# A change to a kernel

A Trainium2 kernel in Tile for eight cores. Each change is traced through the code before it is run; then its result is given, and at the end why.

## The inputs

From the reference program:

~~~python
kernel_name = 'mk_adaln_d1_jaxref_r8_edb1f9'
~~~

The reference program's inputs, by name, type and shape, before any split over the cores:

~~~text
L0_attn_x: bfloat16 [1, 2048, 256]
L0_attn_A_log: bfloat16 [256, 16]
L0_attn_D_param: bfloat16 [256]
L0_attn_x_proj_w: bfloat16 [160, 256]
L0_attn_dt_proj_w: bfloat16 [256, 128]
L0_attn_dt_proj_b: bfloat16 [256]
L0_ffn_gate_w: bfloat16 [704, 256]
L0_ffn_up_w: bfloat16 [704, 256]
L0_ffn_down_w: bfloat16 [256, 704]
L0_ffn_gate_s: bfloat16 [704]
L0_ffn_up_s: bfloat16 [704]
L0_ffn_down_s: bfloat16 [256]
L0_c: bfloat16 [1, 256]
L0_wmod: bfloat16 [256, 1536]
~~~

## The kernel

This version passes the check below.

~~~python
import numpy as np
import concourse.bass as bass
import concourse.tile as tile
from concourse import mybir
from concourse.libnrt import ArmIdentity
from concourse.replica_groups import get_dma_mask_from_physical
DT = mybir.dt
ALU = mybir.AluOpType
AF = mybir.ActivationFunctionType
AX = mybir.AxisListType
F32, BF = DT.float32, DT.bfloat16
NR = 88
EIGHT = ("core_a", "core_b", "hbm")
ALL = [list(range(8))]
def input_shard_spec():
    return {"L0_attn_x": (None, EIGHT, None), "L0_ffn_gate_w": (EIGHT, None), "L0_ffn_up_w": (EIGHT, None),
            "L0_ffn_down_w": (EIGHT, None), "L0_ffn_gate_s": (EIGHT,), "L0_ffn_up_s": (EIGHT,), "L0_ffn_down_s": (EIGHT,)}
def kernel(tc, ins, outs):
    nc = tc.nc
    V, S, P, T, Y = nc.vector, nc.scalar, nc.gpsimd, nc.tensor, nc.sync
    out = outs[0]
    x = ins["L0_attn_x"][0]
    mask_tab = nc.inline_tensor(np.tril(np.ones((8, 8), np.float32), -1), name="mask_tab")
    pid = nc.sync.partition_id()
    with tc.sbuf_pool(name="sb", bufs=1) as sb, tc.psum_pool(name="ps", bufs=1) as ps, \
            tc.tile_pool(name="dr", bufs=1, space=bass.MemoryType.DRAM) as dr:
        def t(shape, dt, name):
            return sb.tile(shape, dt, name=name)
        everyS = t([128, 8, 2], F32, "everyS")
        everyH = [t([128, 8, 16], F32, "everyH%d" % h) for h in range(2)]
        full = [t([128, 8, 256], BF, "full%d" % j) for j in range(2)]
        everyW = t([128, 8, 576], BF, "everyW")
        shared = [everyW[:], everyS[:], everyH[0][:], everyH[1][:], full[0][:], full[1][:]]
        eng = mybir.EngineType
        with tc.manual_schedule(engines={eng.PE, eng.DVE, eng.Activation, eng.Pool, eng.SP}):
            xt = t([128, 2, 256], BF, "xt")
            wmod = t([128, 2, 1536], BF, "wmod")
            ccol = t([128, 2], BF, "ccol")
            dtw = t([128, 2, 128], BF, "dtw")
            xpw = t([128, 256], BF, "xpw")
            bcw = t([32, 256], BF, "bcw")
            alog = t([128, 2, 16], BF, "alog")
            dtb = t([1, 256], BF, "dtb")
            dpar = t([128, 2], BF, "dpar")
            mask = t([128, 8], F32, "mask")
            sc = t([NR, 2], BF, "sc")
            dns = t([32, 1], BF, "dns")
            wn = t([NR, 2, 256], BF, "wn")
            dwn = t([32, 8, 96], BF, "dwn")
            wmg = t([128, 2, 128], BF, "wmg")
            sendW = t([128, 576], BF, "sendW")
            ident = t([128, 128], BF, "ident")
            zeros = t([128, 512], BF, "zeros")
            ones = t([1, 256], BF, "ones")
            mhalf = t([128, 2], F32, "mhalf")
            onec = t([128, 1], F32, "onec")
            epsc = t([128, 1], F32, "epsc")
            Sp = t([128, 2, 9], F32, "Sp")
            apr = [t([128, 16, 128], F32, "apr%d" % h) for h in range(2)]
            hs = [t([128, 16, 128], BF, "hs%d" % h) for h in range(2)]
            E = [t([128, 16, 130], BF, "E%d" % h) for h in range(2)]
            wa = [t([128, 16, 128], BF, "wa%d" % h) for h in range(2)]
            qq = [t([128, 16, 128], BF, "qq%d" % h) for h in range(2)]
            ae = [t([128, 16, 128], BF, "ae%d" % h) for h in range(2)]
            G = [t([128, 16, 128], BF, "G%d" % h) for h in range(2)]
            ch = [[t([128, 16, 128], BF, "ch%d%d" % (h, j)) for j in range(2)] for h in range(2)]
            ec1 = t([128, 16, 128], BF, "ec1")
            ec0 = [t([128, 8, 128], BF, "ec0%d" % q) for q in range(2)]
            ch10 = [t([128, 8, 128], BF, "ch10%d" % q) for q in range(2)]
            sendH = [t([128, 16], F32, "sendH%d" % h) for h in range(2)]
            hc = [t([128, 16], F32, "hc%d" % h) for h in range(2)]
            hw = [t([128, 16, 8], F32, "hw%d" % h) for h in range(2)]
            dH = t([128, 16, 128], BF, "dH")
            Eh = t([128, 16, 128], BF, "Eh")
            u = t([128, 16, 130], BF, "u")
            W = t([128, 2, 16, 8], F32, "W")
            py = [ps.tile([128, 256], F32, name="py%d" % j, tag="py%d" % j, bufs=1) for j in range(2)]
            def pa():
                return ps.tile([128, 512], F32, name="pa", tag="pa", bufs=3)
            def pb():
                return ps.tile([128, 512], F32, name="pb", tag="pb", bufs=2)
            def pm():
                return ps.tile([128, 512], F32, name="pm", tag="pm", bufs=1)
            def fl(ap):
                return ap.rearrange("p a b -> p (a b)")
            def diag(out_ap, col, n):
                P.affine_select(out=out_ap, in_=col.unsqueeze(2).to_broadcast([128, n, 128]), compare_op=ALU.is_equal,
                                fill=0.0, base=0, pattern=[[0, n], [-1, 128]], channel_multiplier=1)
            V.memset(wmg[:], 0.0)
            V.memset(dwn[:, :, 88:96], 0.0)
            wmv = ins["L0_wmod"].rearrange("(k p) n -> p k n", p=128)
            Y.dma_start(out=xt[:], in_=x.rearrange("(p two) d -> p two d", two=2))
            S.dma_start(out=dtw[:], in_=ins["L0_attn_dt_proj_w"].rearrange("(k p) r -> p k r", p=128))
            P.dma_start(out=alog[:], in_=ins["L0_attn_A_log"].rearrange("(k p) n -> p k n", p=128))
            Y.dma_start(out=ccol[:], in_=ins["L0_c"].rearrange("o (k p) -> p (o k)", p=128))
            Y.dma_start(out=xpw[:], in_=ins["L0_attn_x_proj_w"][0:128, :])
            Y.dma_start(out=wmod[:, :, 0:512], in_=wmv[:, :, 0:512])
            Y.dma_start(out=bcw[:], in_=ins["L0_attn_x_proj_w"][128:160, :])
            Y.dma_start(out=dtb[:], in_=ins["L0_attn_dt_proj_b"][:].unsqueeze(0))
            Y.dma_start(out=wmod[:, :, 512:768], in_=wmv[:, :, 512:768])
            for j, nm in enumerate(("gate", "up")):
                Y.dma_start(out=sc[:, j:j + 1], in_=ins["L0_ffn_%s_s" % nm].rearrange("(p o) -> p o", o=1))
            Y.dma_start(out=wmod[:, :, 768:1280], in_=wmv[:, :, 768:1280])
            Y.dma_start(out=dpar[:], in_=ins["L0_attn_D_param"].rearrange("(k p) -> p k", p=128))
            Y.dma_start(out=dns[:], in_=ins["L0_ffn_down_s"].rearrange("(p o) -> p o", o=1))
            Y.dma_start(out=mask[:], in_=mask_tab[bass.ds(pid, 1), :].to_broadcast([128, 8]))
            V.memset(ident[:], 0.0)
            V.memset(zeros[:], 0.0)
            V.memset(mhalf[:], -0.5)
            V.memset(onec[:], 1.0)
            V.memset(epsc[:], 1e-5)
            V.memset(Sp[:], 0.0)
            V.memset(ones[:], 1.0)
            S.preload_act_table_set("natural_log_exp_and_others")
            P.affine_select(out=ident[:], in_=ident[:], compare_op=ALU.not_equal, fill=1.0, base=0,
                            pattern=[[-1, 128]], channel_multiplier=1)
            pidp = nc.gpsimd.partition_id()
            P.dma_start(out=wmg[:, :, 0:32], in_=wmv[:, :, bass.ds(pidp * 32 + 1280, 32)])
            def warm(*sizes):
                p = pm()
                for n in sizes:
                    T.matmul(p[:, 0:n], zeros[:, 0:128], zeros[:, 0:n], start=True, stop=True)
            for j in range(2):
                T.matmul(py[j][:], zeros[:, 0:128], zeros[:, 0:256], start=True, stop=False, skip_group_check=True)
            warm(512, 512, 512, 448)
            st = t([128, 2, 6], F32, "st")
            mv = t([128, 2, 2], F32, "mv")
            ve = t([128, 2], F32, "ve")
            rs = t([128, 2], F32, "rs")
            xn = t([128, 2, 256], BF, "xn")
            sg = t([128, 2], F32, "sg")
            cs = t([128, 2], BF, "cs")
            mod = t([128, 6, 2], F32, "mod")
            Ap = t([128, 2, 16], BF, "Ap")
            dA = [t([128, 16, 128], BF, "dA%d" % h) for h in range(2)]
            def modul(ms, p):
                for i, m in enumerate(ms):
                    for h in range(2):
                        for k in range(2):
                            c0 = m * 256 + h * 128
                            T.matmul(p[:, i * 2 + h:i * 2 + h + 1], wmg[:, k, :] if m == 5 else wmod[:, k, c0:c0 + 128], cs[:, k:k + 1],
                                     start=(k == 0), stop=(k == 1))
                return p
            def modev(p, lo, hi, c):
                V.tensor_copy(out=mod[:, lo:hi, :].rearrange("p a b -> p (a b)"), in_=p[:, lo * 2:hi * 2])
                V.tensor_scalar(out=mod[:, c, :], in0=mod[:, c, :], scalar1=1.0, scalar2=None, op0=ALU.add)
            for j in range(2):
                V.bn_stats(out=st[:, j, :], in_=xt[:, j, :])
            for j in range(2):
                V.bn_aggr(out=mv[:, j, :], in_=st[:, j, :])
            dtwT = t([128, 256], BF, "dtwT")
            dg = t([128, 3, 128], BF, "dg")
            pw = ps.tile([128, 2, 128], BF, name="pw", tag="pb", bufs=2)
            for k in range(2):
                T.transpose(pw[:, k, :], dtw[:, k, :], ident[:])
            S.activation(out=sg[:], in_=ccol[:], func=AF.Exp, scale=-1.0)
            S.copy(out=dtwT[:], in_=fl(pw[:]))
            warm(512, 320)
            V.tensor_scalar(out=sg[:], in0=sg[:], scalar1=1.0, scalar2=None, op0=ALU.add)
            S.activation(out=ve[:], in_=mv[:, :, 1], func=AF.Ln, bias=epsc[:])
            V.reciprocal(out=sg[:], in_=sg[:])
            S.activation(out=rs[:], in_=ve[:], func=AF.Exp, scale=-0.5)
            V.tensor_tensor(out=cs[:], in0=sg[:], in1=ccol[:], op=ALU.mult)
            S.activation(out=Ap[:], in_=alog[:], func=AF.Exp)
            diag(dA[0][:], Ap[:, 0, :], 16)
            diag(dA[1][:, 0:4, :], Ap[:, 1, 0:4], 4)
            for j in range(2):
                V.tensor_scalar(out=xn[:, j, :], in0=xt[:, j, :], scalar1=mv[:, j, 0:1], scalar2=rs[:, j:j + 1], op0=ALU.subtract, op1=ALU.mult)
            w2 = t([128, 2, 256], BF, "w2")
            pq = pb()
            for k in range(2):
                T.matmul(pq[:, k * 256:(k + 1) * 256], xpw[:, k * 128:(k + 1) * 128], dtwT[:], start=True, stop=True)
            S.copy(out=fl(w2[:]), in_=pq[:])
            modev(modul((0, 1), pa()), 0, 2, 1)
            S.preload_act_table(AF.Softplus)
            wbc = t([128, 2, 32], BF, "wbc")
            dx = t([128, 2, 256], BF, "dx")
            dxt = t([128, 2, 256], BF, "dxt")
            dsum = t([128, 2, 128], BF, "dsum")
            Sb = t([128, 2, 128], BF, "Sb")
            sendS = t([128, 2], F32, "sendS")
            cbm = t([128, 16], F32, "cbm")
            cb = t([128, 1], F32, "cb")
            dcb = t([128, 128], BF, "dcb")
            dD = t([128, 2, 128], BF, "dD")
            gt = t([128, 2, 2], F32, "gt")
            gm = t([128, 2, 2], F32, "gm")
            dsf = t([32, 1], F32, "dsf")
            ddn = t([32, 32], BF, "ddn")
            z = t([128, 2, 128], BF, "z")
            dga = t([128, 2, 128], BF, "dga")
            mga = t([128, 2, 8], F32, "mga")
            dpg = t([128, 2], F32, "dpg")
            dsc = t([NR, 2, 96], BF, "dsc")
            Sm = t([128, 2, 8], F32, "Sm")
            px = ps.tile([128, 2, 256], BF, name="px", tag="pa", bufs=3)
            for j in range(2):
                for h in range(2):
                    T.transpose(px[:, h, j * 128:(j + 1) * 128], xn[:, j, h * 128:(h + 1) * 128], ident[:])
            pw2 = ps.tile([128, 2, 32], BF, name="pw2", tag="pa", bufs=3)
            for k in range(2):
                T.transpose(pw2[:, k, :], bcw[:, k * 128:(k + 1) * 128], ident[0:32, 0:32])
            pd = pb()
            for h in range(2):
                T.matmul(pd[:, h * 256:(h + 1) * 256], dtb[:, h * 128:(h + 1) * 128], ones[:], start=(h == 0), stop=False, skip_group_check=True)
            pgt = ps.tile([128, 2, 2], F32, name="pgt", tag="pa", bufs=3)
            modul((2, 5), fl(pgt[:]))
            hT = t([128, 2, 256], BF, "hT")
            for h in range(2):
                V.tensor_scalar(out=hT[:, h, :], in0=px[:, h, :], scalar1=mod[:, 1, h:h + 1], scalar2=mod[:, 0, h:h + 1],
                                op0=ALU.mult, op1=ALU.add)
            V.tensor_copy(out=wbc[:], in_=pw2[:])
            V.tensor_scalar(out=gt[:], in0=pgt[:], scalar1=0.0, scalar2=2.0, op0=ALU.is_ge, op1=ALU.mult)
            V.tensor_copy(out=gm[:], in_=pgt[:])
            V.tensor_scalar(out=dsc[:, 0, :], in0=ident[0:NR, 0:96], scalar1=sc[:, 0:1], scalar2=None, op0=ALU.mult)
            V.scalar_tensor_tensor(out=gm[:], in0=gm[:], scalar=-1.0, in1=gm[:], op0=ALU.mult, op1=ALU.max)
            V.tensor_scalar(out=dsc[:, 1, :], in0=ident[0:NR, 0:96], scalar1=sc[:, 1:2], scalar2=None, op0=ALU.mult)
            for k in range(2):
                for h in range(2):
                    T.matmul(pd[:, h * 256:(h + 1) * 256], w2[:, k, h * 128:(h + 1) * 128], hT[:, k, :], start=False, stop=(k == 1), skip_group_check=True)
            pbt = pm()
            for j in range(2):
                for k in range(2):
                    T.matmul(pbt[:, j * 32:(j + 1) * 32], hT[:, k, j * 128:(j + 1) * 128], wbc[:, k, :],
                             start=(k == 0), stop=(k == 1))
            bct = t([128, 2, 32], BF, "bct")
            pcc = pb()
            for k in range(2):
                T.matmul(pcc[0:16, 0:256], wbc[:, k, 16:32], hT[:, k, :], start=(k == 0), stop=(k == 1))
            V.tensor_copy(out=fl(bct[:]), in_=pbt[:, 0:64])
            V.tensor_scalar(out=gm[:], in0=gm[:], scalar1=0.25, scalar2=None, op0=ALU.max)
            warm(512, 512)
            V.tensor_tensor(out=cbm[:], in0=bct[:, 0, 0:16], in1=bct[:, 0, 16:32], op=ALU.mult)
            dl = t([128, 2, 256], BF, "dl")
            S.activation(out=fl(dl[:]), in_=pd[:], func=AF.Softplus)
            S.preload_act_table(AF.Exp)
            cc16 = t([16, 256], BF, "cc16")
            M = [t([128, 16, 128], BF, "M%d" % j) for j in range(2)]
            for q, j in ((0, 1), (0, 0)):
                diag(M[j][:, q * 8:q * 8 + 8, :], bct[:, j, q * 8:q * 8 + 8], 8)
            with tc.collective(replica_groups=ALL, shared_outs=shared, sems=6) as cc:
                def bcast(i, dst, srcap, acq):
                    cc.remote_dma_broadcast_einops(dst, srcap, remote_sem=cc.sems[i], repeat="R p f -> S p R f")
                    cc.wait_inc(cc.sems[i], 16, acquire=[acq])
                def A1(g):
                    h, ns = g // 4, slice((g % 4) * 4, (g % 4) * 4 + 4)
                    pe = pa()
                    T.matmul(pe[:], dl[:, h, 128:256], fl(dA[h][:, ns, :]), start=True, stop=True)
                    S.activation(out=fl(wa[h][:, ns, :]), in_=pe[:], func=AF.Exp, scale=-1.0)
                def A2(g):
                    h, ns = g // 4, slice((g % 4) * 4, (g % 4) * 4 + 4)
                    pe = pa()
                    for n in range(4):
                        T.matmul(pe[:, n * 128:(n + 1) * 128], dA[h][:, (g % 4) * 4 + n, :], dsum[:, h, :], start=True, stop=True)
                    S.activation(out=apr[h][:, ns, 1:128], in_=pe[:].rearrange("p (n k) -> p n k", n=4)[:, :, 1:128], func=AF.Exp, scale=-1.0)
                def Q(g):
                    h, ns = g // 4, slice((g % 4) * 4, (g % 4) * 4 + 4)
                    V.tensor_tensor(out=qq[h][:, ns, :], in0=wa[h][:, ns, :],
                                    in1=dxt[:, 0:1, h * 128:(h + 1) * 128].to_broadcast([128, 4, 128]), op=ALU.mult)
                pps = {}
                def PPa(g):
                    h, ns = g // 4, slice((g % 4) * 4, (g % 4) * 4 + 4)
                    pp = pps[g] = pb()
                    T.matmul(pp[:], dxt[:, 1, h * 128:(h + 1) * 128], fl(M[1][:, ns, :]), start=True, stop=False, skip_group_check=True)
                def PPb(g):
                    h, pp = g // 4, pps[g]
                    for n in range(4):
                        m = (g % 4) * 4 + n
                        T.matmul(pp[:, n * 128:(n + 1) * 128], qq[h][:, m, :], M[0][:, m, :], start=False, stop=(n == 3), skip_group_check=True)
                def PP(g):
                    PPa(g)
                    PPb(g)
                def SC(g):
                    h, ns = g // 4, slice((g % 4) * 4, (g % 4) * 4 + 4)
                    V.tensor_tensor_scan(out=fl(hs[h][:, ns, :]), data0=fl(apr[h][:, ns, :]), data1=pps[g][:],
                                         initial=0.0, op0=ALU.mult, op1=ALU.add)
                def P2x(g, rhs, o):
                    pe = pa()
                    for n in range(4):
                        T.matmul(pe[:, n * 128:(n + 1) * 128], dA[g // 4][:, (g % 4) * 4 + n, :], rhs, start=True, stop=True)
                    S.activation(out=o, in_=pe[:].rearrange("p (n k) -> p n k", n=4), func=AF.Exp, scale=-1.0)
                def P2a(g):
                    h, ns = g // 4, slice((g % 4) * 4, (g % 4) * 4 + 4)
                    P2x(g, dl[:, h, 0:128], ae[h][:, ns, :])
                def P2b(g):
                    h, ns = g // 4, slice((g % 4) * 4, (g % 4) * 4 + 4)
                    P2x(g, Sb[:, h, :], E[h][:, ns, 1:129])
                def mul(e, o, a, b, n0, n1):
                    e.tensor_tensor(out=o[:, n0:n1, :], in0=a[:, n0:n1, :], in1=b[:, n0:n1, :], op=ALU.mult)
                CR = t([128, 16, 256], BF, "CR")
                Co, Ce = CR[:, :, 128:256], CR[:, :, 0:128]
                def mG(e, h, n0, n1):
                    mul(e, G[h], ae[h], Ce, n0, n1)
                def mCH(h, j):
                    if h:
                        mul(V, ch[1][1], hs[1], Co, 0, 16)
                    elif j:
                        mul(V, ch[0][1], u[:, :, 1:129], Co, 0, 16)
                    else:
                        mul(V, ch[0][0], u[:, :, 0:128], G[0], 0, 16)
                def last_ch(q):
                    a = slice(q * 8, q * 8 + 8)
                    V.tensor_tensor(out=ch10[q][:, :, 1:128], in0=hs[1][:, a, 0:127], in1=G[1][:, a, 1:128], op=ALU.mult)
                def last_ec(q):
                    a = slice(q * 8, q * 8 + 8)
                    V.tensor_tensor(out=ec0[q][:], in0=E[1][:, a, 0:128], in1=G[1][:, a, :], op=ALU.mult)
                def weigh(h):
                    V.tensor_tensor(out=hw[h][:], in0=W[:, h], in1=everyH[h][:].rearrange("p j n -> p n j"), op=ALU.mult)
                def carry(h):
                    V.tensor_reduce(out=hc[h][:], in_=hw[h][:], op=ALU.add, axis=AX.X)
                V.tensor_copy(out=cc16[:], in_=pcc[0:16, 0:256])
                cdr = dr.tile([16, 256], BF, name="cdr")
                Y.dma_start(out=cdr[:], in_=cc16[:])
                Y.dma_start(out=CR[:], in_=cdr[:].unsqueeze(0).to_broadcast([128, 16, 256]))
                for j, nm in enumerate(("gate", "up")):
                    Y.dma_start(out=wn[:, j, :], in_=ins["L0_ffn_%s_w" % nm][:, :])
                Y.dma_start(out=dwn[:, :, 0:88], in_=ins["L0_ffn_down_w"].rearrange("p (r c) -> p r c", r=8))
                V.tensor_tensor(out=dx[:], in0=dl[:], in1=hT[:], op=ALU.mult)
                V.tensor_tensor(out=dsum[:], in0=dl[:, :, 0:128], in1=dl[:, :, 128:256], op=ALU.add)
                def SB(h):
                    V.tensor_tensor_scan(out=Sb[:, h, :], data0=dsum[:, h, :], data1=zeros[:, 0:128], initial=0.0, op0=ALU.add, op1=ALU.add)
                A1(0)
                pdx = ps.tile([128, 2, 256], BF, name="pdx", tag="pm", bufs=1)
                for j in range(2):
                    for h in range(2):
                        T.transpose(pdx[:, j, h * 128:(h + 1) * 128], dx[:, h, j * 128:(j + 1) * 128], ident[:])
                V.scalar_tensor_tensor(out=gt[:], in0=gt[:], scalar=-1.0, in1=gm[:], op0=ALU.add, op1=ALU.mult)
                SB(0)
                V.tensor_copy(out=dxt[:], in_=pdx[:])
                SB(1)
                A1(1)
                A2(0)
                PPa(0)
                for h in range(2):
                    P.memset(apr[h][:, :, 0:1], 0.0)
                    P.memset(E[h][:, :, 0:1], 1.0)
                    P.memset(ch10[h][:, :, 0:1], 0.0)
                Q(0)
                A2(1)
                PPb(0)
                A1(2)
                V.tensor_reduce(out=cb[:], in_=cbm[:], op=ALU.add, axis=AX.X)
                Q(1)
                V.tensor_copy(out=sendS[:], in_=Sb[:, :, 127])
                diag(M[1][:, 8:16, :], bct[:, 1, 8:16], 8)
                bcast(0, everyS[:], sendS[:], everyS[:])
                diag(M[0][:, 8:16, :], bct[:, 0, 8:16], 8)
                diag(dA[1][:, 4:8, :], Ap[:, 1, 4:8], 4)
                diag(dA[1][:, 8:16, :], Ap[:, 1, 8:16], 8)
                PPa(1)
                PPb(1)
                A2(2)
                SC(0)
                A1(3)
                A2(3)
                Q(2)
                PP(2)
                diag(dga[:], gt[:, 0, :], 2)
                P.tensor_tensor(out=Sm[:], in0=everyS[:].rearrange("p j h -> p h j"), in1=mask[:].unsqueeze(1).to_broadcast([128, 2, 8]), op=ALU.mult)
                P.tensor_tensor(out=dpg[:], in0=gt[:, 0, :], in1=dpar[:], op=ALU.mult)
                P.tensor_tensor(out=dsf[:], in0=gt[0:32, 1, 0:1], in1=dns[:], op=ALU.mult)
                P.tensor_tensor(out=mga[:], in0=mask[:].unsqueeze(1).to_broadcast([128, 2, 8]), in1=gt[:, 0, :].unsqueeze(2).to_broadcast([128, 2, 8]), op=ALU.mult)
                P.affine_select(out=ddn[:], in_=dsf[:].to_broadcast([32, 32]), compare_op=ALU.is_equal, fill=0.0, base=0,
                                pattern=[[-1, 32]], channel_multiplier=1)
                diag(dD[:], dpg[:], 2)
                diag(dcb[:].unsqueeze(1), cb[:], 1)
                SC(1)
                P2a(0)
                A1(4)
                A2(4)
                Q(3)
                PP(3)
                SC(2)
                P2a(1)
                mG(P, 0, 0, 4)
                for h in range(2):
                    V.tensor_tensor_scan(out=Sp[:, h, 7::-1], data0=Sm[:, h, ::-1], data1=zeros[:, 0:8], initial=0.0, op0=ALU.add, op1=ALU.add)
                A1(5)
                A2(5)
                Q(4)
                PP(4)
                SC(3)
                P.tensor_copy(out=sendH[0][:], in_=hs[0][:, :, 127])
                for h in range(2):
                    P.tensor_tensor(out=W[:, h], in0=Ap[:, h, :].unsqueeze(2).to_broadcast([128, 16, 8]),
                                    in1=Sp[:, h, 1:9].unsqueeze(1).to_broadcast([128, 16, 8]), op=ALU.mult)
                bcast(1, everyH[0][:], sendH[0][:], everyH[0][:])
                mG(P, 0, 4, 8)
                P2a(2)
                A1(6)
                A2(6)
                S.activation(out=W[:], in_=W[:], func=AF.Exp, scale=-1.0)
                for h in range(2):
                    P.tensor_tensor(out=W[:, h], in0=W[:, h], in1=(mga[:, 1:2, :] if h else mask[:].unsqueeze(1)).to_broadcast([128, 16, 8]), op=ALU.mult)
                mG(P, 0, 8, 12)
                Q(5)
                PP(5)
                SC(4)
                P2a(3)
                mG(P, 0, 12, 16)
                A1(7)
                A2(7)
                Q(6)
                PP(6)
                SC(5)
                P2b(0)
                P2b(1)
                Q(7)
                PP(7)
                weigh(0)
                SC(6)
                carry(0)
                P2b(2)
                P2b(3)
                def eh(a, b):
                    P.tensor_tensor(out=Eh[:, a:b, :], in0=E[0][:, a:b, 1:129], in1=hc[0][:, a:b].unsqueeze(2).to_broadcast([128, b - a, 128]), op=ALU.mult)
                eh(4, 8)
                SC(7)
                P2b(4)
                P2b(5)
                S.copy(out=sendH[1][:], in_=hs[1][:, :, 127])
                bcast(2, everyH[1][:], sendH[1][:], everyH[1][:])
                eh(8, 12)
                eh(12, 16)
                P.tensor_copy(out=u[:, :, 0:1], in_=hc[0][:].unsqueeze(2))
                P2b(6)
                P2b(7)
                for n in range(4):
                    S.activation(out=Eh[:, n, :], in_=E[0][:, n, 1:129], func=AF.Copy, scale=hc[0][:, n:n + 1])
                pw3 = pb()
                for j in range(2):
                    for k in range(2):
                        c0 = (j * 2 + k) * 96
                        T.matmul(pw3[:, c0:c0 + 96], wn[:, j, k * 128:(k + 1) * 128], dsc[:, j, :], start=True, stop=True)
                svw = sendW[:].rearrange("p (c q) -> p c q", c=16)
                S.copy(out=svw[:, :, 0:24].rearrange("p c (jk a) -> p jk c a", a=6), in_=pw3[:, 0:384].rearrange("p (jk c a) -> p jk c a", jk=4, c=16))
                pw4 = pb()
                for a in range(6):
                    T.matmul(pw4[:, a * 32:a * 32 + 32], fl(dwn[:])[:, a::6], ddn[:], start=True, stop=True)
                S.copy(out=svw[:, :, 24:36].rearrange("p c (a e) -> p a c e", a=6), in_=pw4[:, 0:192].rearrange("p (a c e) -> p a c e", a=6, c=16))
                for j in range(2):
                    for h in range(2):
                        T.matmul(py[j][:, h * 128:(h + 1) * 128], hT[:, h, j * 128:(j + 1) * 128], dD[:, h, :], start=False, stop=False, skip_group_check=True)
                for j in range(2):
                    T.matmul(py[j][:], ident[:], xt[:, j, :], start=False, stop=False, skip_group_check=True)
                def ysum(h, j, a, rhs, last=False, n0=0, order=range(16)):
                    for i, n in enumerate(order):
                        T.matmul(py[j][:, h * 128:(h + 1) * 128], a[:, n, :], rhs[:, h, :] if rhs is dga else rhs[:, n0 + n, :], start=False,
                                 stop=(last and i == len(order) - 1), skip_group_check=True)
                bcast(5, everyW[:], sendW[:], everyW[:])
                P2a(4)
                mCH(1, 1)
                ysum(1, 1, ch[1][1], dga)
                mul(V, ec1, E[1][:, :, 1:129], Co, 0, 8)
                weigh(1)
                carry(1)
                diag(dH[:, 4:8, :], hc[1][:, 4:8], 4)
                diag(dH[:, 8:16, :], hc[1][:, 8:16], 8)
                for n in range(4):
                    S.activation(out=dH[:, n, :], in_=ident[:], func=AF.Copy, scale=hc[1][:, n:n + 1])
                V.tensor_tensor(out=u[:, :, 1:129], in0=hs[0][:], in1=Eh[:], op=ALU.add)
                mul(V, ec1, E[1][:, :, 1:129], Co, 8, 16)
                P2a(5)
                P2a(6)
                P2a(7)
                pmo = ps.tile([128, 2, 2], F32, name="pmo", tag="pb", bufs=2)
                modul((3, 4), fl(pmo[:]))
                S.copy(out=mod[:, 3, :], in_=pmo[:, 0, :])
                S.activation(out=mod[:, 4, :], in_=pmo[:, 1, :], func=AF.Identity, bias=onec[:])
                pz = pm()
                for h in range(2):
                    T.matmul(pz[:, h * 128:(h + 1) * 128], dxt[:, 0, h * 128:(h + 1) * 128], dcb[:], start=True, stop=True)
                S.copy(out=fl(z[:]), in_=pz[:, 0:256])
                ysum(1, 1, ec1, dH, order=list(range(4, 16)) + list(range(4)))
                for a, b in ((0, 4), (4, 8), (8, 10)):
                    mG(P, 1, a, b)
                mCH(0, 1)
                ysum(0, 1, ch[0][1], dga, True)
                for h in range(2):
                    T.matmul(py[0][:, h * 128:(h + 1) * 128], z[:, h, :], dga[:, h, :], start=False, stop=False, skip_group_check=True)
                mCH(0, 0)
                ysum(0, 0, ch[0][0], dga)
                x1 = t([128, 2, 256], F32, "x1")
                st2 = t([128, 2, 6], F32, "st2")
                mv2 = t([128, 2, 2], F32, "mv2")
                rs2 = t([128, 2], F32, "rs2")
                xn2 = [t([128, 256], BF, "xn2%d" % j) for j in range(2)]
                h2 = [[t([128, 128], BF, "h2%d%d" % (j, h)) for h in range(2)] for j in range(2)]
                sil = t([128, 2, 6, 128], BF, "sil")
                hd = t([128, 2, 6, 128], BF, "hd")
                res = t([128, 2, 256], BF, "res")
                ov = out[0].rearrange("(r p two) d -> p r two d", r=8, two=2)
                def x1stat(j):
                    V.bn_stats(out=st2[:, j, :], in_=py[j][:])
                    V.bn_aggr(out=mv2[:, j, :], in_=st2[:, j, :])
                    V.tensor_scalar(out=rs2[:, j:j + 1], in0=mv2[:, j, 1:2], scalar1=1e-5, scalar2=None, op0=ALU.add)
                    P.tensor_tensor(out=rs2[:, j:j + 1], in0=rs2[:, j:j + 1], in1=mhalf[:, 0:1], op=ALU.pow)
                def xnorm(j):
                    V.tensor_scalar(out=xn2[j][:], in0=py[j][:], scalar1=mv2[:, j, 0:1], scalar2=None, op0=ALU.subtract)
                    V.tensor_scalar(out=dg[:, 2, :], in0=ident[:], scalar1=rs2[:, j:j + 1], scalar2=None, op0=ALU.mult)
                sq = t([128, 4], F32, "sq")
                scr = t([128, 256], BF, "scr")
                def act_norm():
                    nmu, ssq = sq[:, 1:2], sq[:, 2:3]
                    S.activation(out=x1[:, 1, :], in_=py[1][:], func=AF.Copy, accum_out=sq[:, 0:1])
                    S.activation(out=nmu, in_=sq[:, 0:1], func=AF.Copy, scale=-1.0 / 256)
                    S.activation(out=scr[:], in_=x1[:, 1, :], func=AF.Square, bias=nmu, accum_out=ssq)
                    S.activation(out=ssq, in_=ssq, func=AF.Identity, scale=1.0 / 256, bias=epsc[:])
                    P.tensor_tensor(out=rs2[:, 1:2], in0=ssq, in1=mhalf[:, 0:1], op=ALU.pow)
                    S.activation(out=xn2[1][:], in_=x1[:, 1, :], func=AF.Identity, bias=nmu)
                    S.preload_act_table(AF.Silu)
                    diag(dg[:, 1:2, :], rs2[:, 1:2], 1)
                def normT(j, dgj):
                    pt = ps.tile([128, 128], F32, name="pt0", tag="pb", bufs=2), ps.tile([128, 128], F32, name="pt1", tag="pm", bufs=1)
                    for h in range(2):
                        T.matmul(pt[h][:], xn2[j][:, h * 128:(h + 1) * 128], dg[:, dgj, :], start=True, stop=True)
                    return pt
                def hmod(j, pt):
                    a = 1 if j else 0
                    S.activation(out=h2[j][a][:], in_=pt[a][:], func=AF.Identity, scale=mod[:, 4, a:a + 1], bias=mod[:, 3, a:a + 1])
                    a = 1 - a
                    V.tensor_scalar(out=h2[j][a][:], in0=pt[a][:], scalar1=mod[:, 4, a:a + 1], scalar2=mod[:, 3, a:a + 1],
                                    op0=ALU.mult, op1=ALU.add)
                def x1copy(j):
                    S.copy(out=x1[:, j, :], in_=py[j][:])
                pgs = {}
                def GUmm(j, a, b, pg):
                    w = (b - a) * 128
                    pgs[j, a] = pg
                    for it in range(a, b):
                        for g_ in range(2):
                            c0 = g_ * w + (it - a) * 128
                            for k in range(2):
                                T.matmul(pg[:, c0:c0 + 128], fl(everyW[:])[:, (g_ * 2 + k) * 6 + it::36], h2[j][k][:], start=(k == 0), stop=(k == 1))
                def GUact(j, a, b):
                    S.activation(out=fl(sil[:, j, a:b, :]), in_=pgs[j, a][:, 0:(b - a) * 128], func=AF.Silu)
                def GU(j, a, b, pg=None):
                    GUmm(j, a, b, pg or pa())
                    GUact(j, a, b)
                def HD(j, a, b):
                    w = (b - a) * 128
                    V.tensor_tensor(out=fl(hd[:, j, a:b, :]), in0=fl(sil[:, j, a:b, :]), in1=pgs[j, a][:, w:2 * w], op=ALU.mult)
                pos = {}
                def DN(j, a, b):
                    if a == 0:
                        pos[j] = pb()
                    for it in range(a, b):
                        T.matmul(pos[j][:, 0:256].rearrange("p (rc e) -> p rc e", e=2), hd[:, j, it, :],
                                 everyW[:].rearrange("p r (c q) -> p (r c) q", q=36)[:, :, 24 + it * 2:26 + it * 2], start=(it == 0), stop=(it == 5))
                def RES(j):
                    V.tensor_tensor(out=res[:, j, :], in0=pos[j][:, 0:256], in1=x1[:, j, :], op=ALU.add)
                def FIN(j):
                    sem = cc.sems[4 - j]
                    for arm in tc.SwitchCoreId([eng.Pool, eng.SP], n=512):
                        chip = [ArmIdentity(arm // 8 * 8 + k, n=512) for k in range(8)]
                        to = next(c for c in chip if c.logical % 8 == 0).pa
                        masks = [get_dma_mask_from_physical(c.pa.phys, to.phys) for c in chip]
                        r = arm.logical % 8
                        cc.remote_dma(full[j][:, r, :], res[:, j, :], remote_sem=sem, pid=to.pnc, routing_id=to.rid,
                                      dma_engine_mask=masks[arm % 8])
                        if r == 0:
                            cc.wait_inc(sem, sum(bin(m).count("1") for m in masks), acquire=[full[j][:]])
                            Y.dma_start(out=ov[:, :, j, :], in_=full[j][:])
                mG(V, 1, 10, 16)
                act_norm()
                last_ch(0)
                ysum(1, 0, ch10[0], dga, order=range(8))
                last_ch(1)
                ysum(1, 0, ch10[1], dga, order=range(8))
                last_ec(0)
                ysum(1, 0, ec0[0], dH, order=range(8))
                pt1 = normT(1, 1)
                last_ec(1)
                hmod(1, pt1)
                ysum(1, 0, ec0[1], dH, True, n0=8, order=range(8))
                x1stat(0)
                xnorm(0)
                GU(1, 0, 2)
                GU(1, 2, 4)
                HD(1, 0, 2)
                g3 = pa()
                GUmm(1, 4, 6, g3)
                GUact(1, 4, 6)
                pt0 = normT(0, 2)
                HD(1, 2, 4)
                hmod(0, pt0)
                x1copy(0)
                HD(1, 4, 6)
                DN(1, 0, 2)
                DN(1, 2, 4)
                GU(0, 0, 2)
                DN(1, 4, 6)
                GU(0, 2, 4)
                RES(1)
                FIN(1)
                HD(0, 0, 2)
                GU(0, 4, 5)
                GU(0, 5, 6, py[1])
                HD(0, 2, 4)
                DN(0, 0, 2)
                HD(0, 4, 5)
                HD(0, 5, 6)
                DN(0, 2, 4)
                DN(0, 4, 5)
                DN(0, 5, 6)
                RES(0)
                FIN(0)
~~~

## The check

Each version is built for the chip and then run in the instruction-level simulator with its race detector on. The run must end, and the outputs must be finite and agree with the reference within bounds. A version can fail by a data race, a semaphore race, a deadlock, NaN or inf, wrong values, a read of memory that it has not written, or a refusal by the build. The simulator fills memory that was never written with NaN and refuses most reads of bytes that still belong to an earlier tile. Tile gives a tile its slot at its first write; tiles of one tag take their slots in the order in which the code first writes them, while other ready work may be reordered; a deadlock over slots is found when the kernel is built.

## Change 1, to the kernel above

~~~diff
--- before.py
+++ after.py
@@ -111,6 +111,10 @@
             V.memset(epsc[:], 1e-5)
             V.memset(Sp[:], 0.0)
             V.memset(ones[:], 1.0)
+            for h in range(2):
+                V.memset(apr[h][:, :, 0:1], 0.0)
+                V.memset(E[h][:, :, 0:1], 1.0)
+                V.memset(ch10[h][:, :, 0:1], 0.0)
             S.preload_act_table_set("natural_log_exp_and_others")
             P.affine_select(out=ident[:], in_=ident[:], compare_op=ALU.not_equal, fill=1.0, base=0,
                             pattern=[[-1, 128]], channel_multiplier=1)
@@ -287,8 +291,7 @@
                     P2x(g, Sb[:, h, :], E[h][:, ns, 1:129])
                 def mul(e, o, a, b, n0, n1):
                     e.tensor_tensor(out=o[:, n0:n1, :], in0=a[:, n0:n1, :], in1=b[:, n0:n1, :], op=ALU.mult)
-                CR = t([128, 16, 256], BF, "CR")
-                Co, Ce = CR[:, :, 128:256], CR[:, :, 0:128]
+                Ce, Co = [t([128, 16, 128], BF, "C%d" % j) for j in range(2)]
                 def mG(e, h, n0, n1):
                     mul(e, G[h], ae[h], Ce, n0, n1)
                 def mCH(h, j):
@@ -309,9 +312,11 @@
                 def carry(h):
                     V.tensor_reduce(out=hc[h][:], in_=hw[h][:], op=ALU.add, axis=AX.X)
                 V.tensor_copy(out=cc16[:], in_=pcc[0:16, 0:256])
-                cdr = dr.tile([16, 256], BF, name="cdr")
-                Y.dma_start(out=cdr[:], in_=cc16[:])
-                Y.dma_start(out=CR[:], in_=cdr[:].unsqueeze(0).to_broadcast([128, 16, 256]))
+                cdr = [dr.tile([16, 128], BF, name="cdr%d" % j) for j in range(2)]
+                for j in range(2):
+                    Y.dma_start(out=cdr[j][:], in_=cc16[:, j * 128:(j + 1) * 128])
+                for j, cj in enumerate((Ce, Co)):
+                    Y.dma_start(out=cj[:], in_=cdr[j][:].unsqueeze(0).to_broadcast([128, 16, 128]))
                 for j, nm in enumerate(("gate", "up")):
                     Y.dma_start(out=wn[:, j, :], in_=ins["L0_ffn_%s_w" % nm][:, :])
                 Y.dma_start(out=dwn[:, :, 0:88], in_=ins["L0_ffn_down_w"].rearrange("p (r c) -> p r c", r=8))
@@ -331,10 +336,6 @@
                 A1(1)
                 A2(0)
                 PPa(0)
-                for h in range(2):
-                    P.memset(apr[h][:, :, 0:1], 0.0)
-                    P.memset(E[h][:, :, 0:1], 1.0)
-                    P.memset(ch10[h][:, :, 0:1], 0.0)
                 Q(0)
                 A2(1)
                 PPb(0)
@@ -348,22 +349,15 @@
                 diag(dA[1][:, 4:8, :], Ap[:, 1, 4:8], 4)
                 diag(dA[1][:, 8:16, :], Ap[:, 1, 8:16], 8)
                 PPa(1)
+                A2(2)
                 PPb(1)
-                A2(2)
                 SC(0)
                 A1(3)
                 A2(3)
                 Q(2)
                 PP(2)
-                diag(dga[:], gt[:, 0, :], 2)
                 P.tensor_tensor(out=Sm[:], in0=everyS[:].rearrange("p j h -> p h j"), in1=mask[:].unsqueeze(1).to_broadcast([128, 2, 8]), op=ALU.mult)
-                P.tensor_tensor(out=dpg[:], in0=gt[:, 0, :], in1=dpar[:], op=ALU.mult)
-                P.tensor_tensor(out=dsf[:], in0=gt[0:32, 1, 0:1], in1=dns[:], op=ALU.mult)
                 P.tensor_tensor(out=mga[:], in0=mask[:].unsqueeze(1).to_broadcast([128, 2, 8]), in1=gt[:, 0, :].unsqueeze(2).to_broadcast([128, 2, 8]), op=ALU.mult)
-                P.affine_select(out=ddn[:], in_=dsf[:].to_broadcast([32, 32]), compare_op=ALU.is_equal, fill=0.0, base=0,
-                                pattern=[[-1, 32]], channel_multiplier=1)
-                diag(dD[:], dpg[:], 2)
-                diag(dcb[:].unsqueeze(1), cb[:], 1)
                 SC(1)
                 P2a(0)
                 A1(4)
@@ -380,13 +374,13 @@
                 Q(4)
                 PP(4)
                 SC(3)
-                P.tensor_copy(out=sendH[0][:], in_=hs[0][:, :, 127])
+                P2a(2)
+                S.copy(out=sendH[0][:], in_=hs[0][:, :, 127])
                 for h in range(2):
                     P.tensor_tensor(out=W[:, h], in0=Ap[:, h, :].unsqueeze(2).to_broadcast([128, 16, 8]),
                                     in1=Sp[:, h, 1:9].unsqueeze(1).to_broadcast([128, 16, 8]), op=ALU.mult)
                 bcast(1, everyH[0][:], sendH[0][:], everyH[0][:])
                 mG(P, 0, 4, 8)
-                P2a(2)
                 A1(6)
                 A2(6)
                 S.activation(out=W[:], in_=W[:], func=AF.Exp, scale=-1.0)
@@ -398,6 +392,13 @@
                 SC(4)
                 P2a(3)
                 mG(P, 0, 12, 16)
+                diag(dga[:], gt[:, 0, :], 2)
+                P.tensor_tensor(out=dpg[:], in0=gt[:, 0, :], in1=dpar[:], op=ALU.mult)
+                P.tensor_tensor(out=dsf[:], in0=gt[0:32, 1, 0:1], in1=dns[:], op=ALU.mult)
+                P.affine_select(out=ddn[:], in_=dsf[:].to_broadcast([32, 32]), compare_op=ALU.is_equal, fill=0.0, base=0,
+                                pattern=[[-1, 32]], channel_multiplier=1)
+                diag(dD[:], dpg[:], 2)
+                diag(dcb[:].unsqueeze(1), cb[:], 1)
                 A1(7)
                 A2(7)
                 Q(6)
@@ -455,11 +456,16 @@
                 weigh(1)
                 carry(1)
                 diag(dH[:, 4:8, :], hc[1][:, 4:8], 4)
-                diag(dH[:, 8:16, :], hc[1][:, 8:16], 8)
+                diag(dH[:, 8:12, :], hc[1][:, 8:12], 4)
+                diag(dH[:, 12:16, :], hc[1][:, 12:16], 4)
+                mul(V, ec1, E[1][:, :, 1:129], Co, 8, 16)
+                V.tensor_tensor(out=u[:, :, 1:129], in0=hs[0][:], in1=Eh[:], op=ALU.add)
                 for n in range(4):
                     S.activation(out=dH[:, n, :], in_=ident[:], func=AF.Copy, scale=hc[1][:, n:n + 1])
-                V.tensor_tensor(out=u[:, :, 1:129], in0=hs[0][:], in1=Eh[:], op=ALU.add)
-                mul(V, ec1, E[1][:, :, 1:129], Co, 8, 16)
+                pz = pm()
+                for h in range(2):
+                    T.matmul(pz[:, h * 128:(h + 1) * 128], dxt[:, 0, h * 128:(h + 1) * 128], dcb[:], start=True, stop=True)
+                S.copy(out=fl(z[:]), in_=pz[:, 0:256])
                 P2a(5)
                 P2a(6)
                 P2a(7)
@@ -467,17 +473,13 @@
                 modul((3, 4), fl(pmo[:]))
                 S.copy(out=mod[:, 3, :], in_=pmo[:, 0, :])
                 S.activation(out=mod[:, 4, :], in_=pmo[:, 1, :], func=AF.Identity, bias=onec[:])
-                pz = pm()
+                ysum(1, 1, ec1, dH, order=[4, 5, 6, 7, 0, 1, 8, 9, 10, 11, 2, 3, 12, 13, 14, 15])
                 for h in range(2):
-                    T.matmul(pz[:, h * 128:(h + 1) * 128], dxt[:, 0, h * 128:(h + 1) * 128], dcb[:], start=True, stop=True)
-                S.copy(out=fl(z[:]), in_=pz[:, 0:256])
-                ysum(1, 1, ec1, dH, order=list(range(4, 16)) + list(range(4)))
+                    T.matmul(py[0][:, h * 128:(h + 1) * 128], z[:, h, :], dga[:, h, :], start=False, stop=False, skip_group_check=True)
                 for a, b in ((0, 4), (4, 8), (8, 10)):
                     mG(P, 1, a, b)
                 mCH(0, 1)
                 ysum(0, 1, ch[0][1], dga, True)
-                for h in range(2):
-                    T.matmul(py[0][:, h * 128:(h + 1) * 128], z[:, h, :], dga[:, h, :], start=False, stop=False, skip_group_check=True)
                 mCH(0, 0)
                 ysum(0, 0, ch[0][0], dga)
                 x1 = t([128, 2, 256], F32, "x1")
~~~

### Trace

1. The hunks, in order.
   - Column memsets of `apr`, `E` and `ch10` go from Pool (after `PPa(0)`) to `V`, before the collective.
   - `CR` (`[128, 16, 256]` BF) splits into tiles `C0` and `C1` of `[128, 16, 128]`, named `Ce` and `Co`.
   - `cdr` splits into two DRAM tiles `[16, 128]`, with four DMAs on `Y` instead of two.
   - `A2(2)` moves between `PPa(1)` and `PPb(1)` (tags `pa`, `pb`).
   - `dga`, `dpg`, `dsf`, `ddn`, `dD` and `dcb` move on Pool to after `mG(P, 0, 12, 16)`.
   - `P2a(2)` moves up, and the `sendH[0]` copy goes from Pool to `S`.
   - The `dH` diag over 8:16 splits in two, and `ec1` 8:16 swaps with `u`.
   - `pz` and the `z` copy (tag `pm`) move before `P2a(5)`.
   - The `ec1` ysum gets a new order, and the `z` matmuls into `py[0]` move earlier.

2. Memsets. `V.memset(apr[h][:, :, 0:1], 0.0)` runs for h = 0 and 1. `ch10` has two entries (`for q in range(2)`), so `ch10[h]` is in range. Can a later writer overwrite column 0? `A2` writes `apr[h][:, ns, 1:128]`, `P2b` writes `E[h][:, ns, 1:129]`, and `last_ch` writes `ch10[q][:, :, 1:128]`. All are disjoint from column 0. The readers are `SC`, which flattens columns 0 to 127 of `apr`, `last_ec`, which reads `E[1][:, a, 0:128]`, and the ysum over `ch10`. All follow in the code, and Tile makes the read-after-write waits. VectorE memset into SBUF is legal. Every byte the Pool block wrote is still written, and earlier.

3. `E` is 130 wide. Does any read reach column 129? Reads are `0:128` and `1:129`, the latter ending at column 128. Nothing touches 129.

4. C split. `Ce, Co = [t(..., "C%d" % j) for j in range(2)]` gives `Ce` = `C0` and `Co` = `C1`. Bytes per partition are 16·128·2 = 4096 twice, equal to the old 8192, so SBUF does not grow. The loop `for j, cj in enumerate((Ce, Co))` loads j=0 from `cdr[0]`, which holds `cc16[:, 0:128]`, and j=1 from `cdr[1]`, which holds `cc16[:, 128:256]`. Formerly `Ce` was `CR[:, :, 0:128]` and `Co` the upper half, so row n receives the same values. `mul` indexes `b[:, n0:n1, :]`, valid on a tile as on an AP.

5. Could the two list tiles share one slot and overwrite each other? `t` passes `name=name` and creates every SBUF tile through one expression, with pool `bufs=1`; `everyH0` and `everyH1` are made and kept live by that route. `cdr0` and `cdr1` carry distinct names in the same manner. The slots are separate.

6. Is a broadcast ordered after the write of its `cdr[j]`? On `Y` the order is write 0, write 1, read 0, read 1. The Trainium skill's DMA page says the same queue does not order a DMA that reads an earlier one's bytes; a completion wait must. `cdr` is a Tile DRAM tile, so that dependency is tracked and waited on. The destination has 128 partitions outermost and the source holds 2048 elements per repeat: shapes agree at `[128, 16, 128]`.

7. `A2(2)` between the halves of PP(1). TensorE order becomes `PPa(1)`, four `A2(2)` matmuls, `PPb(1)`. `pps[1]` is in a `pb` tile and `A2(2)` in `pa`, different banks. Does opening a start group elsewhere clear the bits of `pps[1]`? The skill's PSUM page confines the clear to the bank written, so `PPb(1)` still accumulates. For slots, `pa` first writes run A1(0), A1(1), A2(0), A2(1), A1(2), A2(2): the last needs A2(0) evacuated by `S`, which waits on nothing later. No cycle forms.

8. Moved Pool block. The first readers of the results: `ddn` in the `pw4` matmuls, `dD` in the `py` matmuls after them, `dga` in `ysum(1, 1, ch[1][1], dga)`, `dcb` in `pz`. All come after `mG(P, 0, 12, 16)` in the code. `mga` stays early, ahead of its use in the `W` product. Inputs `gt`, `dpar`, `dns` and `cb` are finished earlier and not rewritten. Can Pool stall the chain in a circle? `mG(P, 0, 12, 16)` needs `P2a(3)` from `S`, whose matmul precedes; neither needs the moved diags.

9. `sendH[0]`. `S.copy(out=sendH[0][:], in_=hs[0][:, :, 127])` needs all of SC(0) to SC(3). SC(3) needs `A2(3)` on `S`, earlier, and `PP(3)` on TensorE, earlier. `PP(4)` precedes the copy on TensorE and takes the `pb` slot of `pps[2]`, freed by SC(2), before SC(3) on `V`. So `S` waits only on earlier work. `P2a(2)` keeps its place before `A1(6)`, so the order of `pa` is unchanged there. The broadcast follows and depends on `sendH[0]`; `cc.sems[1]` and its count of 16 are untouched.

10. `dH`, `ec1`, `u`. Diags cover 4:8, 8:12, 12:16, and `S` writes 0 to 3: all 16 columns. `ec1` gets 0:8 then 8:16, both before its ysum. `u` columns 1:129 still precede `mCH(0, 1)`. The order list 4–7, 0, 1, 8–11, 2, 3, 12–15 has 16 entries, none repeated, so the sum is the same set of terms.

11. `pz`. Tag `pm` has one slot; the owner before it is `pdx`, released after the `dxt` copy long before, and the next is `pt1` in `normT`. The sequence is unchanged. TensorE runs `pz` after `ysum(1, 1, ch[1][1], dga)`; it needs `dcb`, done on Pool before `eh`. `S` copies `z` after its four `dH` activations, which wait on `carry(1)`, on `V` after `weigh(1)` and independent of later `S` work. Then `P2a(5)` to `P2a(7)` follow. Does TensorE's `ec1` ysum hold `S`? It follows the `pz`, `P2a(5)` to `P2a(7)` and `pmo` matmuls, and these `S` items need no later TensorE work, so no loop.

12. `py`. The `z` matmuls use `start=False` on `py[0]`, opened by the zero matmul, and come after the `z` copy in the code. `py[1]` still ends with `ysum(0, 1, ch[0][1], dga, True)` and `py[0]` with the last `ec0` ysum. Its evacuations follow those.

13. Weighing. No step ended in a fault. The riskiest new access is the broadcast of `cdr[j]` into `Ce` and `Co`, closed by Tile's tracked write on `cdr[j]` and the match of `cc16[:, j * 128:(j + 1) * 128]` to `enumerate((Ce, Co))`. Next is the `sendH[0]` copy on `S`, whose waits all lie on earlier work. The forecast is that the version passes.

Verdict before the run: it passes the check (chance of passing: 88 in 100).

### Result

The version passed the check.

## Why change 1 passed

A near version read memory that it had not written, or went out of bounds:

~~~text
concourse.bass_interp.WorkerFailure: Worker process crashed during simulation: 1 (exit code 1), 2 (exit code 1), 3 (exit code 1), 4 (exit code 1), 5 (exit code 1), 6 (exit code 1), 7 (exit code 1), 8 (exit code 1)
Worker 1 raised RuntimeError: Attempt to read data for sbuf tensor hs0_137 (id: 37) accessed memory that's partially uninitialized
(The other workers' errors are in this exception's `raised`, and on stderr.)
~~~

From that version to this one:

~~~diff
--- before.py
+++ after.py
@@ -359,4 +359,5 @@
                 P.tensor_tensor(out=Sm[:], in0=everyS[:].rearrange("p j h -> p h j"), in1=mask[:].unsqueeze(1).to_broadcast([128, 2, 8]), op=ALU.mult)
                 P.tensor_tensor(out=mga[:], in0=mask[:].unsqueeze(1).to_broadcast([128, 2, 8]), in1=gt[:, 0, :].unsqueeze(2).to_broadcast([128, 2, 8]), op=ALU.mult)
+                SC(1)
                 P2a(0)
                 A1(4)
@@ -374,11 +375,11 @@
                 PP(4)
                 SC(3)
+                P2a(2)
+                S.copy(out=sendH[0][:], in_=hs[0][:, :, 127])
                 for h in range(2):
                     P.tensor_tensor(out=W[:, h], in0=Ap[:, h, :].unsqueeze(2).to_broadcast([128, 16, 8]),
                                     in1=Sp[:, h, 1:9].unsqueeze(1).to_broadcast([128, 16, 8]), op=ALU.mult)
+                bcast(1, everyH[0][:], sendH[0][:], everyH[0][:])
                 mG(P, 0, 4, 8)
-                P2a(2)
-                S.copy(out=sendH[0][:], in_=hs[0][:, :, 127])
-                bcast(1, everyH[0][:], sendH[0][:], everyH[0][:])
                 A1(6)
                 A2(6)
@@ -399,5 +400,4 @@
                 diag(dD[:], dpg[:], 2)
                 diag(dcb[:].unsqueeze(1), cb[:], 1)
-                SC(1)
                 A1(7)
                 A2(7)
~~~

The easiest place to break was the read of `hs[0]` for the exchange `bcast(1, ...)`: `S.copy(out=sendH[0][:], in_=hs[0][:, :, 127])` takes column 127 of all 16 rows, so all four scans `SC(0)` to `SC(3)` must have written them. The lines that keep it right are `SC(1)`, standing before `P2a(0)`, and `SC(3)`, standing before the copy.

The near version had `SC(1)` only after the moved diags, before `A1(7)`, while the copy stood earlier. `SC(1)` is the only writer of rows 4 to 7 of `hs[0]` (g = 1, `ns` = 4:8). When the copy ran, those rows had never been written, and the message names that tensor: `hs0_137`, "partially uninitialized". The reader is not named, but the code reads `hs[0]` in only two places: this copy, and the sum into `u[:, :, 1:129]`, which stands after the late scan.

The rule comes from the code and the message: Tile derives a dependency from accesses already traced, so a read placed before its writer in the code waits for no such write. The moves of `P2a(2)` and `bcast(1, ...)` in the same difference do not explain the message: neither writes `hs[0]`.

The other new reads (`Ce`, `Co`, `cdr[j]`, the columns that the moved memsets write) all follow their writers in the code.

On a chip. No chip run of this version is shown, and a pass in the simulator leaves that open.

The trace in hindsight. The forecast was right. Step 9 decided it: it says the copy "needs all of SC(0) to SC(3)" and places the waits on earlier work, which is the very condition the near version broke. It placed SC(2) before SC(3) but did not say where `SC(0)` and `SC(1)` stand.

The list in step 7, "`pa` first writes run A1(0), A1(1), A2(0), A2(1), A1(2), A2(2)", is right, and so is "the last needs A2(0) evacuated": with three `pa` slots, the sixth write reuses the slot of the third, which is A2(0). 

The pass settles the doubts over slots in steps 7 and 11.

To carry over. When scans, copies or sends are reordered in a Tile kernel, list every writer whose values a moved read needs and check that each stands before the read in the code.
